# A change to a kernel

A Trainium2 kernel in Tile for eight cores. Each change is traced through the code before it is run; then its result is given, and at the end why.

## The inputs

From the reference program:

~~~python
kernel_name = 'mk_adj_preln_d1_adj_r2_a94aad'
_drawn_inputs = setup_float32
def setup_float32(seed: int=0):
    np.random.seed(seed)
    _w = jnp.asarray
    def _rec_inputs():
        import jax
        import jax.numpy as jnp
        _gk = jax.random.key(0)
        x = 7.22e-05 + 1 * jax.random.normal(jax.random.fold_in(_gk, 1), (8, 1024, 512), jnp.float32)
        _a = jax.random.bernoulli(jax.random.fold_in(_gk, 2), 0.015625, (8, 1024, 1024))
        _a = jnp.logical_or(_a, jnp.swapaxes(_a, -1, -2))
        _a = jnp.logical_or(_a, jnp.eye(1024, dtype=bool))
        _af = _a.astype(jnp.float32)
        _af = _af * jax.random.uniform(jax.random.fold_in(_gk, 3), (8, 1024, 1024), jnp.float32, 0.05, 4.42607)
        adj = _af
        return (x, adj)
    x, adj = _rec_inputs()
    def _L0_gnn_setup():
        import jax, jax.numpy as jnp
        import numpy as np
        NUM_HEADS = 16
        key = jax.random.key(0)
        ks = jax.random.split(key, 7)
        B, N, D = (16, 256, 512)
        return {'x': jax.random.normal(ks[0], (B, N, D), dtype=jnp.float32), 'spatial_encoding': jax.random.normal(ks[1], (B, N, N), dtype=jnp.float32), 'edge_encoding': jax.random.normal(ks[2], (B, N, N), dtype=jnp.float32), 'Wq': jax.random.normal(ks[3], (D, D), dtype=jnp.float32) * D ** (-0.5), 'Wk': jax.random.normal(ks[4], (D, D), dtype=jnp.float32) * D ** (-0.5), 'Wv': jax.random.normal(ks[5], (D, D), dtype=jnp.float32) * D ** (-0.5), 'Wo': jax.random.normal(ks[6], (D, D), dtype=jnp.float32) * D ** (-0.5)}
    _L0_gnn_all = _L0_gnn_setup()
    _L0_gnn_in = {k: v for k, v in _L0_gnn_all.items() if k in ('Wq', 'Wk', 'Wv', 'Wo')}
    del _L0_gnn_all
    return {'x': x, 'adj': adj, 'L0_gnn_Wq': _L0_gnn_in['Wq'], 'L0_gnn_Wk': _L0_gnn_in['Wk'], 'L0_gnn_Wv': _L0_gnn_in['Wv'], 'L0_gnn_Wo': _L0_gnn_in['Wo']}
def setup_float32(seed=0):
    import zlib
    import numpy as np
    out = dict(_drawn_inputs(seed))
    spreads = {}
    factors = {'L0_gnn_Wq': 3.331, 'L0_gnn_Wk': 3.282}
    for name, (base, spread) in spreads.items():
        noise = np.random.default_rng([zlib.crc32(name.encode()), seed]).standard_normal(out[name].shape)
        drawn = base * np.exp(spread * noise) if base else spread * noise
        out[name] = jnp.asarray(drawn.astype(out[name].dtype))
    for name, factor in factors.items():
        out[name] = (out[name] * factor).astype(out[name].dtype)
    return out
def setup_inputs():
    return {k: jnp.asarray(v).astype(jnp.bfloat16) for k, v in setup_float32(0).items()}
~~~

## The kernel

This version passes the check below.

~~~python
from concourse import mybir
import concourse.bass as bass
import concourse.masks as masks
BF = mybir.dt.bfloat16
F32 = mybir.dt.float32
ACTF = mybir.ActivationFunctionType
ALU = mybir.AluOpType
ET_ = mybir.EngineType
N, D, H, HD = 1024, 512, 16, 32
NT = N // 128
KT = D // 128
HG = 4
CH = 256
NCH = N // CH
SCALE = D ** -0.5
EPS = 1e-5
LAG = 5
FIRST_AV = 7
TAIL = 12
SLACK, URGENT = 0.35, 1.2
ADJ_AT = (16, 20, 24, 28, 32, 36, 40, 44)
ADJ_MAX, REC_MIN, REC_MAX = 16.0, 1e-30, 1e13
OPEN_AT = 44
def input_shard_spec():
    ax = ("core_a", "core_b", "hbm")
    return {"x": (ax, None, None), "adj": (ax, None, None)}
def kernel(tc, ins, outs):
    nc = tc.nc
    x, adj = ins["x"], ins["adj"]
    out = outs[0]
    with (
        tc.sbuf_pool(name="const", bufs=1) as cp,
        tc.psum_pool(name="ps_s", bufs=2) as ps_s,
        tc.psum_pool(name="ps_a", bufs=1) as ps_a,
        tc.psum_pool(name="ps_m", bufs=1) as ps_m,
    ):
        xs = cp.tile([128, NT, D], BF, name="xs")
        xr = x[0].rearrange("(t p) d -> p t d", p=128)
        wall = cp.tile([128, 4, KT, D], BF, name="wall")
        wraw = {nm: wall[:, i] for i, nm in enumerate(("Wk", "Wq", "Wv", "Wo"))}
        wr = {nm: ins["L0_gnn_" + nm][:, :].rearrange("(t p) d -> p t d", p=128) for nm in wraw}
        adjs = cp.tile([128, NT, N], BF, name="adjs")
        ar = adj[0].rearrange("(t p) m -> p t m", p=128)
        for i in range(2):
            nc.sync.dma_start(out=xs[:, 2 * i:2 * i + 2, :], in_=xr[:, 2 * i:2 * i + 2, :])
        for nm in ("Wk", "Wq"):
            nc.sync.dma_start(out=wraw[nm][:, 0, :], in_=wr[nm][:, 0, :])
        nc.sync.dma_start(out=xs[:, 4:8, :], in_=xr[:, 4:8, :])
        nc.sync.dma_start(out=wraw["Wv"], in_=wr["Wv"])
        nc.sync.dma_start(out=adjs[:, 0:2, :], in_=ar[:, 0:2, :])
        nc.sync.dma_start(out=adjs[:, 2:4, :], in_=ar[:, 2:4, :])
        for nm in ("Wk", "Wq"):
            nc.sync.dma_start(out=wraw[nm][:, 1:4, :], in_=wr[nm][:, 1:4, :])
        for c in (2, 3):
            nc.sync.dma_start(out=adjs[:, 2 * c:2 * c + 2, :], in_=ar[:, 2 * c:2 * c + 2, :])
        nc.sync.dma_start(out=wraw["Wo"], in_=wr["Wo"])
        warm = cp.tile([128, 512], BF, name="warm")
        nc.gpsimd.memset(warm[:], 0.0)
        ident = cp.tile([128, 128], BF, name="ident")
        masks.make_identity(nc, ident[:])
        Vx = [[cp.tile([128, 4, 4, HD + 1], BF, name=f"V{g}{q}") for q in range(2)] for g in range(HG)]
        for g in range(HG):
            for q in range(2):
                nc.gpsimd.memset(Vx[g][q][:, :, :, HD:HD + 1], 1.0)
        hT = [[cp.tile([128, 2, 512], BF, name=f"hT{h}{k}") for k in range(2)] for h in range(2)]
        hn = [cp.tile([128, D], BF, name=f"hn{t}") for t in range(NT)]
        wkq = [cp.tile([128, 2, KT, 128], BF, name=f"wkq{g}") for g in range(HG)]
        wT = {nm: cp.tile([128, KT, D], BF, name="T" + nm) for nm in ("Wv", "Wo")}
        qT = [cp.tile([128, N], BF, name=f"qT{g}") for g in range(HG)]
        kT = [cp.tile([128, N], BF, name=f"kT{g}") for g in range(HG)]
        ET = [cp.tile([128, NT, CH], BF, name=f"ET{c}") for c in range(NCH)]
        recs = cp.tile([128, NT, H], F32, name="recs")
        good = cp.tile([128, NT * H + NT], BF, name="good")
        ones = cp.tile([128, 16], BF, name="ones")
        nc.gpsimd.memset(ones[:], 1.0)
        flag_all = cp.tile([1, 8, 16], F32, name="flag_all")
        flag_i = cp.tile([1, 1], mybir.dt.int32, name="flag_i")
        with (
            tc.sbuf_pool(name="work", bufs=2) as wp,
            tc.sbuf_pool(name="pp", bufs=9) as pp,
            tc.manual_schedule(engines={ET_.PE, ET_.Activation, ET_.DVE, ET_.Pool, ET_.SP}),
        ):
            def dummy(n, pool=None, name="misc"):
                p = (pool or ps_m).tile([128, 512], F32, name=name)
                for i in range(n):
                    nc.tensor.matmul(p[:], warm[:, 0:128], warm[:], start=True, stop=True, skip_group_check=True)
            sts = [cp.tile([128, 4, 6], F32, name=f"st{hf}") for hf in range(2)]
            def bn(t):
                nc.vector.bn_stats(sts[t // 4][:, t % 4, :], xs[:, t, :])
            def ln_stats(hf):
                ts = range(hf * 4, hf * 4 + 4)
                st = sts[hf]
                mv = wp.tile([128, 4, 2], F32, name="mv")
                for j, t in enumerate(ts):
                    nc.vector.bn_aggr(mv[:, j, :], st[:, j, :])
                ve = wp.tile([128, 4], F32, name="ve")
                nc.vector.tensor_scalar(ve[:], mv[:, :, 1], EPS, None, op0=ALU.add)
                sd = wp.tile([128, 4], F32, name="sd")
                nc.scalar.activation(sd[:], ve[:], ACTF.Sqrt)
                rs = wp.tile([128, 4], F32, name="rs")
                nc.vector.reciprocal(rs[:], sd[:])
                return mv, rs
            def ln_norm(hf, mv, rs, on_act, on_pool):
                nb = wp.tile([128, 4], F32, name="nb")
                nc.vector.scalar_tensor_tensor(nb[:], mv[:, :, 0], -1.0, rs[:], op0=ALU.mult, op1=ALU.mult)
                for j in range(4):
                    t = hf * 4 + j
                    if j in on_act:
                        nc.scalar.activation(hn[t][:], xs[:, t, :], ACTF.Identity, bias=nb[:, j:j + 1],
                                             scale=rs[:, j:j + 1])
                    else:
                        eng = nc.gpsimd if j in on_pool else nc.vector
                        eng.tensor_scalar(hn[t][:], xs[:, t, :], rs[:, j:j + 1], nb[:, j:j + 1],
                                          op0=ALU.mult, op1=ALU.add)
            def trans_h(hf, evac1):
                ps = [ps_m.tile([128, 2, 512], BF, name="misc"), ps_a.tile([128, 2, 512], BF, name="po")]
                for j in range(4):
                    for kt in range(KT):
                        nc.tensor.transpose(ps[kt // 2][:, kt % 2, j * 128:(j + 1) * 128],
                                            hn[hf * 4 + j][:, kt * 128:(kt + 1) * 128], ident[:])
                nc.vector.tensor_scalar(hT[hf][0][:], ps[0][:], 0.0, None, op0=ALU.max)
                evac1(hT[hf][1][:], ps[1][:])
            def relu_act(o, i):
                nc.scalar.activation(o, i, ACTF.Relu)
            def relu_dve(o, i):
                nc.vector.tensor_scalar(o, i, 0.0, None, op0=ALU.max)
            bank = {"pool": (ps_m, "misc")}
            done = {(0, 0, 0), (1, 0, 0)}
            def bank_tile(shape, dt):
                pool, name = bank["pool"]
                return pool.tile(shape, dt, name=name)
            def job_kq(g, copy=nc.vector.tensor_copy):
                p = {}
                def step(i):
                    if i == 0:
                        p[0] = bank_tile([128, 2, KT, 128], BF)
                    nm = ("Wk", "Wq")[i]
                    for kt in range(KT):
                        nc.tensor.transpose(p[0][:, i, kt, :], wraw[nm][:, g, kt * 128:(kt + 1) * 128], ident[:])
                    if i == 1:
                        copy(wkq[g][:], p[0][:])
                return [lambda i=i: step(i) for i in range(2)]
            def job_trans(nm, kh, copy=nc.vector.tensor_copy):
                p = {}
                def step(k2):
                    if k2 == 0:
                        p[0] = bank_tile([128, 2, 512], BF)
                    kt = kh * 2 + k2
                    for ot in range(KT):
                        nc.tensor.transpose(p[0][:, k2, ot * 128:(ot + 1) * 128],
                                            wraw[nm][:, ot, kt * 128:(kt + 1) * 128], ident[:])
                    if k2 == 1:
                        copy(wT[nm][:, kh * 2:kh * 2 + 2, :], p[0][:])
                        done.add((nm, kh))
                return [lambda i=i: step(i) for i in range(2)]
            def job_proj(which, g, hf):
                p = {}
                dst = (kT, qT)[which]
                def step(kt):
                    if kt == 0:
                        p[0] = bank_tile([128, 512], F32)
                    nc.tensor.matmul(p[0][:], wkq[g][:, which, kt, :], hT[hf][kt // 2][:, kt % 2, :],
                                     start=kt == 0, stop=kt == KT - 1)
                    if kt == KT - 1:
                        nc.vector.tensor_copy(dst[g][:, hf * 512:(hf + 1) * 512], p[0][:])
                        done.add((which, g, hf))
                return [lambda i=i: step(i) for i in range(KT)]
            def job_v(g, q):
                p = {}
                def step(j):
                    if j == 0:
                        p[0] = bank_tile([128, 4, 4, HD], F32)
                    for kt in range(KT):
                        nc.tensor.matmul(p[0][:, j], hT[q][kt // 2][:, kt % 2, j * 128:(j + 1) * 128],
                                         wT["Wv"][:, kt, g * 128:(g + 1) * 128],
                                         start=j == 0 and kt == 0, stop=j == 3 and kt == KT - 1,
                                         skip_group_check=True)
                    if j == 3:
                        nc.vector.tensor_copy(Vx[g][q][:, :, :, 0:HD], p[0][:])
                        done.add(("v", g, q))
                return [lambda i=i: step(i) for i in range(4)]
            def make_E(c):
                p = ps_s.tile([128, NT, CH], BF, name="s")
                for mt in range(NT):
                    for j in range(2):
                        nc.tensor.transpose(p[:, mt, j * 128:(j + 1) * 128],
                                            adjs[:, 2 * c + j, mt * 128:(mt + 1) * 128], ident[:])
                nc.scalar.activation(ET[c][:], p[:], ACTF.Exp, scale=2.0)
            def run(job):
                for s in job:
                    s()
            bank["pool"] = (ps_s, "s")
            dummy(8)
            for t in range(4):
                bn(t)
            mv0, rs0 = ln_stats(0)
            run(job_kq(0, copy=nc.scalar.copy))
            ln_norm(0, mv0, rs0, (2,), (3,))
            bn(4)
            bn(5)
            dummy(3, ps_s, "s")
            trans_h(0, relu_act)
            run(job_trans("Wv", 0, nc.scalar.copy))
            bn(6)
            bn(7)
            pk = ps_m.tile([128, 512], F32, name="misc")
            pq = ps_a.tile([128, 512], F32, name="po")
            for w, p in ((0, pk), (1, pq)):
                for kt in range(KT):
                    nc.tensor.matmul(p[:], wkq[0][:, w, kt, :], hT[0][kt // 2][:, kt % 2, :],
                                     start=kt == 0, stop=kt == KT - 1)
            mv1, rs1 = ln_stats(1)
            nc.scalar.copy(qT[0][:, 0:512], pq[:])
            nc.vector.tensor_copy(kT[0][:, 0:512], pk[:])
            ln_norm(1, mv1, rs1, (), (3,))
            BLK = [(0, 256), (256, 256), (512, 256), (768, 256), (768, 128), (896, 128)]
            phases = ([(c, 0) for c in (0, 1, 2, 3)]
                      + [(0, 1), (1, 1), (0, 2), (1, 2), (0, 3), (2, 1), (1, 3), (2, 2), (2, 3)]
                      + [(c, g) for c in (4, 5) for g in range(1, HG)])
            tiles = [(c, g, tp, h) for c, g in phases for tp in range(NT * BLK[c][1] // 512) for h in range(4)]
            units = [tiles[i:i + 3] for i in range(0, len(tiles), 3)]
            NU = len(units)
            fill = [[2, job_proj(0, 0, 1)], [5, job_trans("Wv", 1)], [6, job_v(0, 0)], [8, job_v(0, 1)],
                    [10, job_proj(1, 0, 1)]]
            for g, d in ((1, 20), (2, 31), (3, 41)):
                fill += [[d, job_kq(g)], [d, job_proj(0, g, 0)], [d, job_proj(1, g, 0)], [d, job_proj(0, g, 1)],
                         [d + 4, job_v(g, 0)], [d + 5, job_v(g, 1)]]
            fill += [[47, job_proj(1, 1, 1)], [48, job_trans("Wo", 0)], [48, job_trans("Wo", 1)]]
            fill += [[57, job_proj(1, 2, 1)], [63, job_proj(1, 3, 1)]]
            E_AT = {1: 0, 5: 1, 10: 2, 15: 3}
            state = {"P": {}, "po": None, "oT": {}, "lag": 0.0, "nav": 0}
            def geom(c, tp):
                n0, w = BLK[c]
                nk = 512 // w
                return n0, w, [tp * nk + k for k in range(nk)]
            def do_S(u):
                needed = {k for c, g, tp, h in units[u] for m in geom(c, tp)[2]
                          for k in ((0, g, m // 4), (1, g, BLK[c][0] // 512))}
                while not needed <= done:
                    one_step(u, True)
                ps = ps_s.tile([128, 3, 512], F32, name="s")
                n = len(units[u])
                for k in range(4):
                    for j, (c, g, tp, h) in enumerate(units[u]):
                        n0, w, mts = geom(c, tp)
                        if k >= len(mts):
                            continue
                        mt = mts[k]
                        nc.tensor.matmul(ps[:, j, k * w:(k + 1) * w],
                                         kT[g][h * 32:(h + 1) * 32, mt * 128:(mt + 1) * 128],
                                         qT[g][h * 32:(h + 1) * 32, n0:n0 + w],
                                         start=k == 0, stop=k == len(mts) - 1, skip_group_check=True)
                P = pp.tile([128, 3, 512], BF, name="P")
                nc.scalar.activation(P[:, 0:n], ps[:, 0:n], ACTF.Exp, scale=SCALE)
                state["P"][u] = P
            def do_mult(u):
                P = state["P"][u]
                eng = nc.gpsimd if (u % 4 == 3 and u < NU - TAIL) else nc.vector
                j = 0
                while j < len(units[u]):
                    c, g, tp, h = units[u][j]
                    e = j
                    while e < len(units[u]) and units[u][e][:3] == (c, g, tp):
                        e += 1
                    n0, w, mts = geom(c, tp)
                    eb = ET[n0 // CH][:, mts[0]:mts[-1] + 1, n0 % CH:n0 % CH + w]
                    Pv = P[:, j:e].rearrange("p j (k n) -> p j k n", n=w)
                    if e - j > 1:
                        eng.tensor_tensor(Pv, Pv, eb.unsqueeze(1).to_broadcast([128, e - j, len(mts), w]),
                                          op=ALU.mult)
                    else:
                        eng.tensor_tensor(Pv[:, 0], Pv[:, 0], eb, op=ALU.mult)
                    j = e
            av = [(u, j) for u in range(NU) for j in range(len(units[u]))]
            def do_AV(it):
                left = 4
                state["nav"] = 0
                while av and left and max(av[0][0] + (LAG if av[0][0] < NU - TAIL else 2), FIRST_AV) <= it:
                    u, j = av[0]
                    c, g, tp, h = units[u][j]
                    n0, w, mts = geom(c, tp)
                    if not {("v", g, m // 4) for m in mts} <= done:
                        break
                    av.pop(0)
                    left -= 1
                    state["nav"] += 1
                    P = state["P"][u]
                    if tp == 0 and h == 0:
                        state["po"] = ps_a.tile([128, w // 128, 4, HD + 1], F32, name="po")
                    po = state["po"]
                    for k, mt in enumerate(mts):
                        for nt in range(w // 128):
                            nc.tensor.matmul(po[:, nt, h, :], P[:, j, k * w + nt * 128:k * w + nt * 128 + 128],
                                             Vx[g][mt // 4][:, mt % 4, h, :],
                                             start=(mt == 0 and h == 0 and nt == 0),
                                             stop=(mt == NT - 1 and h == 3 and nt == w // 128 - 1),
                                             skip_group_check=True)
                    if mts[-1] == NT - 1 and h == 3:
                        end_phase(c, g)
                        break
            def end_phase(c, g):
                print("DBG end", c, g, state["it"], "fill", len(fill), [(j[0], len(j[1])) for j in fill[:6]])
                po = state["po"]
                ntn = BLK[c][1] // 128
                t0 = BLK[c][0] // 128
                rec = recs[:, t0:t0 + ntn, g * 4:g * 4 + 4]
                nc.vector.reciprocal(rec, po[:, :, :, HD])
                on = wp.tile([128, ntn, 4, HD], BF, name=f"on{ntn}")
                nc.vector.tensor_tensor(on[:], po[:, :, :, 0:HD],
                                        rec.unsqueeze(3).to_broadcast([128, ntn, 4, HD]), op=ALU.mult)
                add_job(1, 1, [lambda: phase_T(c, g, on)])
            later = []
            def add_job(wait, slack, job):
                later.append((state["it"] + wait, [state["it"] + wait + slack, job]))
            def release(it, force=False):
                for item in list(later):
                    if item[0] <= it or force:
                        later.remove(item)
                        at = 1 if fill and len(fill[0]) == 3 else 0
                        while at < len(fill) and fill[at][0] <= item[1][0]:
                            at += 1
                        fill.insert(at, item[1])
            oTt = [cp.tile([128, HG, 128], BF, name=f"oT{t}") for t in range(NT)]
            def phase_T(c, g, on):
                n0, w = BLK[c]
                ntn = w // 128
                p = bank_tile([128, ntn, 128], BF)
                for nt in range(ntn):
                    nc.tensor.transpose(p[:, nt, :], on[:, nt].rearrange("p h d -> p (h d)"), ident[:])
                for nt in range(ntn):
                    nc.vector.tensor_copy(oTt[n0 // 128 + nt][:, g, :], p[:, nt, :])
                done.add((c, g))
                if g == HG - 1 and c < len(BLK) - 1:
                    y = wp.tile([128, ntn, D], BF, name=f"y{ntn}")
                    for nt in range(ntn):
                        add_job(1, 2 + nt, job_out(c, nt, ntn, y))
            def job_out(c, nt, ntn, y):
                p = {}
                t = BLK[c][0] // 128 + nt
                def step(g):
                    if g == 0:
                        p[0] = bank_tile([128, 512], F32)
                    nc.tensor.matmul(p[0][:], oTt[t][:, g, :], wT["Wo"][:, g, :], start=g == 0, stop=g == HG - 1)
                    if g == HG - 1:
                        nc.vector.tensor_tensor(y[:, nt, :], p[0][:], xs[:, t, :], op=ALU.add)
                        if nt == ntn - 1:
                            sends.append((state["it"] + 1, c, y))
                return [lambda i=i: step(i) for i in range(HG)]
            def last_out(gs):
                t = NT - 1
                if gs[0] == 0:
                    state["fin"] = ps_s.tile([128, 512], F32, name="s")
                    nc.tensor.matmul(state["fin"][:], ident[:], xs[:, t, :], start=True, stop=False)
                for g in gs:
                    nc.tensor.matmul(state["fin"][:], oTt[t][:, g, :], wT["Wo"][:, g, :], start=False,
                                     stop=g == HG - 1)
                if gs[-1] == HG - 1:
                    y = wp.tile([128, 1, D], BF, name="y1")
                    nc.scalar.copy(y[:, 0, :], state["fin"][:])
                    exchange(len(BLK) - 1, y)
            sends = []
            land2 = cp.tile([128, 8, 2, D], BF, name="land2")
            adjv = adjs[:].rearrange("p t (h d) -> p t h d", h=2)
            wallv = wall[:].rearrange("p w (a t) d -> p (w a) t d", t=2)
            wallo = wall[:].rearrange("p w (a t) d -> p (w a) t d", t=1)
            slots_of = {0: adjv, 1: wallv, 2: land2[:], 4: wallo[:, 0:8], 5: wallo[:, 8:16]}
            outs_of = {0: adjs[:], 1: wall[:], 2: land2[:], 4: wall[:, 0:2], 5: wall[:, 2:4]}
            sem_of = {0: 0, 1: 1, 2: 2, 4: 0, 5: 1}
            state["cc"] = None
            def adj_step(i):
                u16 = mybir.dt.uint16
                f = land2[:].rearrange("p r t d -> p (r t d)").rearrange("p (t m) -> p t m", t=NT)
                if i < 4:
                    b = f[:, 2 * i:2 * i + 2, :]
                    nc.vector.tensor_scalar(b.bitcast(u16), adjs[:, 2 * i:2 * i + 2, :].bitcast(u16), 0x7FFF, None,
                                            op0=ALU.bitwise_and)
                    nc.vector.tensor_tensor(b[:, :, 0:512], b[:, :, 0:512], b[:, :, 512:1024], op=ALU.max)
                elif i < 6:
                    b = f[:, 4 * (i - 4):4 * (i - 4) + 4, :]
                    nc.vector.tensor_tensor(b[:, :, 0:256], b[:, :, 0:256], b[:, :, 256:512], op=ALU.max)
                elif i == 6:
                    for w in (128, 64):
                        nc.vector.tensor_tensor(f[:, :, 0:w], f[:, :, 0:w], f[:, :, w:2 * w], op=ALU.max)
                else:
                    am = wp.tile([128, NT], F32, name="am")
                    nc.vector.tensor_reduce(am[:], f[:, :, 0:64], axis=mybir.AxisListType.X, op=ALU.max)
                    le = wp.tile([128, NT], F32, name="le")
                    nc.vector.tensor_scalar(le[:], am[:], ADJ_MAX, None, op0=ALU.is_le)
                    nc.vector.scalar_tensor_tensor(good[:, NT * H:], am[:], 0.0, le[:], op0=ALU.is_gt, op1=ALU.mult)
            def flag():
                rf = recs[:].rearrange("p t h -> p (t h)")
                le = wp.tile([128, NT * H], F32, name="rle")
                nc.vector.tensor_scalar(le[:], rf, REC_MAX, None, op0=ALU.is_le)
                nc.vector.scalar_tensor_tensor(good[:, 0:NT * H], rf, REC_MIN, le[:], op0=ALU.is_ge, op1=ALU.mult)
                gm = wp.tile([128, 1], BF, name="gm")
                nc.vector.tensor_reduce(gm[:], good[:], axis=mybir.AxisListType.X, op=ALU.min)
                p = ps_m.tile([1, 16], F32, name="misc")
                nc.tensor.matmul(p[:], gm[:], ones[:], start=True, stop=True)
                mine = wp.tile([1, 16], F32, name="flag")
                nc.vector.tensor_scalar(mine[:], p[:], 127.5, None, op0=ALU.is_lt)
                cc = state["h"]
                inc = cc.remote_dma_broadcast_einops(flag_all[:], mine[:], remote_sem=cc.sems[2],
                                                     repeat="R p f -> S p R f")
                cc.wait_inc(cc.sems[2], inc, acquire=[flag_all[:]])
                nc.vector.tensor_reduce(flag_i[:], flag_all[:, :, 0], axis=mybir.AxisListType.X, op=ALU.max)
            def open_cc(blocks):
                if state["cc"]:
                    state["cc"].__exit__(None, None, None)
                state["cc"] = tc.collective(replica_groups=[list(range(8))],
                                            shared_outs=[outs_of[c] for c in blocks] + [flag_all[:]] * (len(blocks) == 2),
                                            sems=3)
                state["h"] = state["cc"].__enter__()
            def exchange(c, y):
                print("DBG exch", c, state["it"], NU)
                n0, w = BLK[c]
                cc = state["h"]
                recv = cc.sems[sem_of[c]]
                slots = slots_of[c]
                inc = cc.remote_dma_broadcast_einops(slots, y[:], remote_sem=recv, repeat="R p t d -> S p R t d")
                cc.wait_inc(recv, inc, acquire=[outs_of[c]])
                for r in range(8):
                    nc.sync.dma_start(out=out[r, n0:n0 + w].rearrange("(t p) d -> p t d", p=128), in_=slots[:, r])
                if c == 2:
                    open_cc((4, 5))
            banks = [(ps_m, "misc"), (ps_a, "po")]
            ended = {"misc": -1, "po": -1}
            def pick_bank(it):
                for b in banks[:2 if it < FIRST_AV - 1 else 1]:
                    if ended[b[1]] < it:
                        return b
                return None
            def one_step(it, force=False):
                job = fill[0]
                if len(job) == 2:
                    b = pick_bank(it) or (banks[0] if force else None)
                    if b is None:
                        return False
                    bank["pool"] = b
                    job.append(b[1])
                s = job[1].pop(0)
                if not job[1]:
                    fill.pop(0)
                    ended[job[2]] = it
                s()
                return True
            def run_fill(it):
                budget = 1.33 + (1.76 if it in E_AT else 0.0)
                used = state["lag"] + 0.38 + 0.2 * state["nav"] + (0.9 if it in E_AT else 0.0)
                while fill and used + 0.22 <= budget + (SLACK if fill[0][0] > it + 2 else URGENT if it < NU - 8 else 9):
                    if not one_step(it):
                        break
                    used += 0.22
                state["lag"] = max(0.0, used - budget)
            it = 0
            while it < NU or av or fill or later:
                state["it"] = it
                if it < NU:
                    do_S(it)
                if it == 1:
                    trans_h(1, relu_dve)
                if it in E_AT:
                    make_E(E_AT[it])
                do_AV(it)
                if it >= NU and "fin" not in state and (len(BLK) - 1, 1) in done:
                    last_out([0, 1])
                if it >= OPEN_AT and not state["cc"] and {("Wo", 0), ("Wo", 1)} <= done:
                    open_cc((0, 1, 2))
                if 0 < it <= NU:
                    release(it)
                    run_fill(it)
                elif it:
                    release(it, True)
                    while fill:
                        one_step(it, True)
                        release(it, True)
                for item in list(sends):
                    if item[0] <= it or it >= NU:
                        sends.remove(item)
                        exchange(*item[1:])
                if 0 < it <= NU:
                    do_mult(it - 1)
                if it in ADJ_AT:
                    adj_step(ADJ_AT.index(it))
                it += 1
            last_out([2, 3] if 'fin' in state else [0, 1, 2, 3])
            flag()
            state["cc"].__exit__(None, None, None)
        fl = nc.values_load(flag_i[0:1, 0:1], min_val=0, max_val=1)
        with tc.If(fl != 0):
            exact(tc, x, ar, out, xs, qT, kT, Vx, wT["Wo"], ident, adjs, ps_s, ps_a, ps_m)
def exact(tc, x, ar, out, xs, qT, kT, Vx, woT, ident, land, ps_s, ps_a, ps_m):
    nc = tc.nc
    AX = mybir.AxisListType.X
    with tc.sbuf_pool(name="slow", bufs=2) as sp, tc.sbuf_pool(name="slow1", bufs=1) as sp1:
        y = sp1.tile([128, NT, D], BF, name="y")
        for t in range(NT):
            a2 = sp.tile([128, N], BF, name="a2")
            nc.sync.dma_start(out=a2[:], in_=ar[:, t, :])
            nc.vector.tensor_scalar(a2[:], a2[:], 2.0, None, op0=ALU.mult)
            on = sp.tile([128, H, HD], BF, name="on")
            for h in range(H):
                g, r = h // 4, (h % 4) * 32
                s = ps_s.tile([128, 2, 512], F32, name="s")
                for j in range(2):
                    nc.tensor.matmul(s[:, j], qT[g][r:r + 32, t * 128:(t + 1) * 128],
                                     kT[g][r:r + 32, j * 512:(j + 1) * 512], start=True, stop=True)
                a = sp.tile([128, N], F32, name="a")
                nc.vector.scalar_tensor_tensor(a[:], s[:].rearrange("p j n -> p (j n)"), SCALE, a2[:],
                                               op0=ALU.mult, op1=ALU.add)
                st = sp.tile([128, 6], F32, name="st")
                nc.vector.tensor_reduce(st[:, 0:1], a[:], axis=AX, op=ALU.max)
                nc.vector.tensor_reduce(st[:, 1:2], a[:], axis=AX, op=ALU.min)
                nc.vector.scalar_tensor_tensor(st[:, 2:3], st[:, 1:2], -1.0, st[:, 0:1], op0=ALU.mult, op1=ALU.max)
                nc.vector.tensor_scalar(st[:, 3:4], st[:, 0:1], -1.0, None, op0=ALU.mult)
                P = sp.tile([128, N], BF, name="P")
                nc.scalar.activation(P[:], a[:], ACTF.Exp, bias=st[:, 3:4], accum_out=st[:, 4:5])
                nc.vector.reciprocal(st[:, 5:6], st[:, 4:5])
                nc.vector.scalar_tensor_tensor(st[:, 5:6], st[:, 2:3], 0.0, st[:, 5:6], op0=ALU.is_gt, op1=ALU.mult)
                pt = ps_m.tile([128, NT, 128], BF, name="misc")
                for mt in range(NT):
                    nc.tensor.transpose(pt[:, mt, :], P[:, mt * 128:(mt + 1) * 128], ident[:])
                PT = sp.tile([128, NT, 128], BF, name="PT")
                nc.vector.tensor_copy(PT[:], pt[:])
                o = ps_a.tile([128, HD], F32, name="po")
                for mt in range(NT):
                    nc.tensor.matmul(o[:], PT[:, mt, :], Vx[h // 4][mt // 4][:, mt % 4, h % 4, 0:HD], start=mt == 0, stop=mt == NT - 1)
                nc.vector.tensor_scalar(on[:, h, :], o[:], st[:, 5:6], None, op0=ALU.mult)
            ot = ps_m.tile([128, HG, 128], BF, name="misc")
            for g in range(HG):
                nc.tensor.transpose(ot[:, g, :], on[:, 4 * g:4 * g + 4, :].rearrange("p h d -> p (h d)"), ident[:])
            oT = sp.tile([128, HG, 128], BF, name="oT")
            nc.vector.tensor_copy(oT[:], ot[:])
            w = ps_a.tile([128, D], F32, name="po")
            for g in range(HG):
                nc.tensor.matmul(w[:], oT[:, g, :], woT[:, g, :], start=g == 0, stop=g == HG - 1)
            nc.vector.tensor_tensor(y[:, t, :], w[:], xs[:, t, :], op=ALU.add)
        slots = land[:].rearrange("p t (h d) -> p t h d", h=2)
        for c in range(NCH):
            with tc.collective(replica_groups=[list(range(8))], shared_outs=[land[:]], sems=1) as cc:
                inc = cc.remote_dma_broadcast_einops(slots, y[:, 2 * c:2 * c + 2, :], remote_sem=cc.sems[0],
                                                     repeat="R p t d -> S p R t d")
                cc.wait_inc(cc.sems[0], inc, acquire=[land[:]])
            for r in range(8):
                nc.sync.dma_start(out=out[r, c * CH:(c + 1) * CH].rearrange("(t p) d -> p t d", p=128),
                                  in_=slots[:, r])
~~~

## The check

Each version is built for the chip and then run in the instruction-level simulator with its race detector on. The run must end, and the outputs must be finite and agree with the reference within bounds. A version can fail by a data race, a semaphore race, a deadlock, NaN or inf, wrong values, a read of memory that it has not written, or a refusal by the build. The simulator fills memory that was never written with NaN and refuses most reads of bytes that still belong to an earlier tile. Tile gives a tile its slot at its first write; tiles of one tag take their slots in the order in which the code first writes them, while other ready work may be reordered; a deadlock over slots is found when the kernel is built. The race detector takes semaphore waits and drains, with what follows from them, as order. Queue order serves between TensorE's matmuls and transposes, except in the row-tile case below; on another engine it does not order a compute instruction's write after an earlier compute instruction's read, whatever the distance. It also counts as data races, when nothing orders them, two engines on one PSUM bank and 32-partition quadrant, reads included; two matmuls from different row tiles of one tiling mode into one bank and quadrant; and two Pool instructions in which different Q7 cores both read or both write the same 16 partitions, the cores being counted from each operand's start partition. A wait on an engine's compute instruction covers its earlier compute instructions. Most reads of SBUF or PSUM bytes last written under another tensor's name are refused, padding included.

## Change 1, to the kernel above

~~~diff
--- before.py
+++ after.py
@@ -17,7 +17,7 @@
 LAG = 5
 FIRST_AV = 7
 TAIL = 12
-SLACK, URGENT = 0.35, 1.2
+SLACK, URGENT = 0.35, 0.7
 ADJ_AT = (16, 20, 24, 28, 32, 36, 40, 44)
 ADJ_MAX, REC_MIN, REC_MAX = 16.0, 1e-30, 1e13
 OPEN_AT = 44
@@ -446,10 +446,14 @@
             def run_fill(it):
                 budget = 1.33 + (1.76 if it in E_AT else 0.0)
                 used = state["lag"] + 0.38 + 0.2 * state["nav"] + (0.9 if it in E_AT else 0.0)
-                while fill and used + 0.22 <= budget + (SLACK if fill[0][0] > it + 2 else URGENT if it < NU - 8 else 9):
+                n = 0
+                while fill and n < (2 if 7 < it < NU - 8 and fill[0][0] > it + 2 else 4) and used + 0.22 <= budget + (SLACK if fill[0][0] > it + 2 else URGENT if it < NU - 8 else 9):
                     if not one_step(it):
                         break
                     used += 0.22
+                    n += 1
+                if n == 0 and FIRST_AV < it < NU and pick_bank(it):
+                    dummy(1)
                 state["lag"] = max(0.0, used - budget)
             it = 0
             while it < NU or av or fill or later:
~~~

### Trace

1. Hunks.
 - Hunk 1 lowers `URGENT` from 1.2 to 0.7. It alters only how many fill steps `run_fill` takes per trip.
 - Hunk 2 adds a step cap `n` (2 or 4) to the loop. It also adds `if n == 0 and FIRST_AV < it < NU and pick_bank(it): dummy(1)`. That `dummy(1)` takes a new `ps_m` tile of tag `misc` (`bufs=1`, one 2 KiB bank) and writes it with one matmul from `warm`.

2. Operands of the dummy. `warm[:, 0:128]` and `warm[:]` are bf16 and were zeroed by `nc.gpsimd.memset(warm[:], 0.0)`. The output is 512 fp32 columns, which fits one bank, with `start=True`. Nothing reads it. The operands are legal, so what remains is the slot.

3. Hunk 1 and the cap on the early trips. Question: can a job begun on tag `po` still be open when `do_AV` first takes a `po` tile at it=7? Trips by hand, with budget 1.33 (3.09 at it=1 and it=5):
 - it=1: used 0.38+0.9=1.28. `job_proj(0,0,1)` takes 4 steps on misc and ends, `ended["misc"]=1`, lag 0.
 - it=2: used 0.38, limit 1.68. `job_trans("Wv",1)` takes 2 steps on misc (ended 2). `job_v(0,0)` picks `po` for 2 steps, reaching n=4.
 - it=3: `job_v(0,0)` ends (`po`=3). `job_v(0,1)` takes 2 steps on misc.
 - it=4: `job_v(0,1)` ends (misc=4). `job_proj(1,0,1)` takes 2 steps on `po`.
 - it=5: that job ends (`po`=5). `job_kq(1)` runs both steps on misc (misc=5). Used is 2.16, lag 0.
 - it=6: `banks[:1]` applies. `job_proj(0,1,0)` runs 4 steps on misc, used 1.26, misc=6, lag 0.

 No job holds `po` at it=7, so that question closes at `banks[:2 if it < FIRST_AV - 1 else 1]` together with this count.

4. `do_S` needs on these trips. Unit 2 reaches tp=2 (mt 4), which needs `(0,0,1)`. That was done at it=1, so no forced steps disturb the count. Later units up to 8 stay in g=0 with n0 at 0 or 256, so `(1,0,0)` suffices.

5. it=7. `do_AV` admits units 0 to 2, because `max(u+5, 7) <= 7`. Tiles 0 to 3 have tp=0 and mts 0 and 1, and `("v",0,0)` is done, so nav=4. Used is 0.38+0.8=1.18. The head is `[20, job_proj(1,1,0)]`, and 20 > 9 gives `SLACK`, limit 1.68. The bank is misc, since 6 < 7.
 - Step kt=0: 1.40.
 - Step kt=1: 1.62.
 - A third step would need 1.84, so the loop stops with n=2.
 - Lag is 1.62−1.33=0.29.

 The job is half done. Its `p[0]` holds the single misc slot, with kt=2, kt=3 and the `tensor_copy` still unwritten.

6. it=8. Tiles 4 to 7 (tp=1, mts 2 and 3, `("v",0,0)`) give nav=4 again. Used is 0.29+0.38+0.80=1.47. The loop test is 1.47+0.22=1.69 <= 1.68, which is false, since 20 > 10 still selects `SLACK`. So n=0.

7. Does `pick_bank(8)` see the open job? It tests only `ended[b[1]] < it`. `ended` is set in `one_step` only under `if not job[1]`, that is, at a job's last step. `ended["misc"]` is still 6, and 6 < 8 returns `(ps_m, "misc")`. The guard shows when the last job ended, not whether one is open. `dummy(1)` therefore runs mid-job.

8. What that does to the slot. The dummy's first write needs the one misc slot. The slot is released only after every accessor of `p[0]`: matmuls kt=2 and kt=3, then the DVE copy. Those are written at it=9 or later, after the dummy. `tc.manual_schedule(engines={ET_.PE, ...})` includes PE, so the two remaining matmuls stand behind the dummy on PE. The dummy waits for them and they wait behind the dummy: a cycle. No second buffer exists, since `ps_m` has `bufs=1`.

9. Other places, briefly. When `fill` is empty, or its head is a fresh job, a dummy finds misc free after the earlier copy, so those calls are harmless. When the next job is refused for `ended == it`, `pick_bank` is also None and no dummy is issued. Later nav=4 trips may repeat the fault, but it=8 comes first.

10. Weighing. The margin of 1.69 against 1.68 is 0.01, far above float error, and the counts use only build-time numbers, so the cycle does not depend on timing. No wrong value or race can come first, because the slot wait is met when the kernel is built. The forecast is a deadlock over the `misc` slot, between the it=8 dummy and `job_proj(1,1,0)`.

Verdict before the run: it deadlocks (chance of passing: 4 in 100).

### Result

The version deadlocked.

~~~text
concourse.bass_interp.DeadlockException: Deadlock detected!
Tile misc_565 (needed by I-566, InstMatmult from kernel.py::86) is waiting for a slot of tag 'misc' (without tag= or offset=, a tile's tag is its name) of pool 'ps_m' (bufs=1); all of that tag's slots are held by misc_535.
If the tiles on a line above must be live at the same time, raise bufs= for their tag or give some of them another tag.
Core 0, ins I-569, InstMatmult from kernel.py::249 deadlocked waiting for instruction I-566, InstMatmult from kernel.py::86 to start in instruction I-569
Core 0, ins I-570, InstMatmult from kernel.py::249 deadlocked waiting for instruction I-569, InstMatmult from kernel.py::249 to start in instruction I-570
Core 0, ins I-571, InstMatmult from kernel.py::249 deadlocked waiting for instruction I-570, InstMatmult from kernel.py::249 to start in instruction I-571
Core 0, ins I-573, InstMatmult from kernel.py::249 deadlocked waiting for instruction I-570, InstMatmult from kernels/tile_own_d7
~~~

## Trying a fix

Steps 7 and 8 found it: I-566, the dummy's matmul, needs misc_565 while misc_535, the open `job_proj(1,1,0)` tile, holds the slot; that job's matmuls I-569 and I-570 queue behind. The dummy must be skipped whenever `fill[0]` has its third entry, the open-job mark.

~~~diff
--- before.py
+++ after.py
@@ -453,5 +453,5 @@
                     used += 0.22
                     n += 1
-                if n == 0 and FIRST_AV < it < NU and pick_bank(it):
+                if n == 0 and FIRST_AV < it < NU and not (fill and len(fill[0]) == 3) and pick_bank(it):
                     dummy(1)
                 state["lag"] = max(0.0, used - budget)
~~~

An open job always stays at `fill[0]` with three entries, since `release` inserts behind it, so every remaining dummy follows all accesses of the previous `misc` tile. The new risk is slower fill: late `job_v` steps could hold back `do_AV` until the 9 `P` slots run out. The lag still pays for about 1.6 steps a trip, and `do_S` forces the projections, at it=48 with `job_v(3,1)` ahead of `job_proj(1,1,1)`, so that seems unlikely. Chance of passing: 90 in 100.

The patched version passed the check.

The run confirms that the `fill[0]` test cures the cycle; the patched version was not run on a chip. It gives up the filler matmul on trips with an open job and keeps the rest of the change. The cause's "that job's matmuls I-569 and I-570" is false: line 249 is the score matmul in `do_S`, here of it=9, while the matmul of `job_proj` is line 162. The pass also bears out that the `P` slots suffice.

## Why change 1 failed

A tile of a one-slot tag gets its slot only after every use of the tile before it, and under the manual schedule PE keeps the written order. The message states the slot half of this rule. Before the change, only fill jobs took `misc` tiles between `trans_h(1, relu_dve)` and `flag()`, and `fill[0]` stayed the open job until its last step, so no other `misc` tile was first written in the middle of one.

On a chip. The build stops while the instructions are being ordered, so no program exists and nothing reaches a chip.

The trace in hindsight. The forecast was right. Steps 5 to 8 decided it: two steps of `job_proj(1,1,0)` at it=7, none at it=8, and a `pick_bank` that knows only finished jobs. The failing run settles the doubt whether the 0.01 margin holds. Step 8 names the remaining matmuls of the job as stuck; the message prints score matmuls of it=9, which stand behind the dummy on PE in the same way. Step 9's remark that later trips may repeat the fault was not tested apart; the patched guard covers those trips too.

To carry over. When a change adds a tile of a one-slot tag inside a loop that issues jobs on that same tag piecemeal, check that its guard tests whether such a job is still open, not merely when the last one ended. Count the first trips until a job is left half issued.
